# A change to a kernel

A Trainium2 kernel in raw Bass. Each change is traced through the code before it is run; then its result is given, and at the end why.

## The kernel

This version passes the check below. Parts that the changes do not touch are left out, as marked.

~~~python
from contextlib import ExitStack
import numpy as np
import concourse.bass as bass
from concourse import mybir
F32, F16, I32 = mybir.dt.float32, mybir.dt.float16, mybir.dt.int32
ALU = mybir.AluOpType
ACT = mybir.ActivationFunctionType
AX = mybir.AxisListType.X
P = 128
HEADS, HD = 16, 8
Q = 32
CH = P // Q
HPG = Q // HD
SEQ = 512
TPS = SEQ // P
EXPERTS, WIDTH = 8, 512
FC = WIDTH // P
EW = 3 * WIDTH
UNIT = 256
XS = SEQ + 2
SW = 2.0 ** 8
SA = 2.0 ** 8
SS = 2.0 ** 4
SY = 2.0 ** 6
CONST = {}
def constants(routed):
# ... lines 27 to 46 left out
    for name, a in parts.items():
        a = np.asarray(a, np.float32)
        CONST[name] = (at, a.shape[1])
        at += a.shape[1]
        out.append(a)
    return np.concatenate(out, 1)
def build(nc, nb, x, decay, per_head, maa, wT, bias, bias_rows, gateT, w1e, w3e, w2e, w1s, w3s, w2s, const, out):
    NTOK = nb * SEQ
    NT = NTOK // P
    SHARED = NTOK // UNIT
    ROUTED = 2 * NTOK // UNIT + EXPERTS - 1
    NU = SHARED + ROUTED
    NG = nb // 4
    NA = TPS * NG
    TPU = UNIT // P
    NTHR = NTOK // UNIT
    rows_in = nc.dram_tensor("sorted_rows", (ROUTED * UNIT, P), F32, kind="Internal").ap()
    rows_out = nc.dram_tensor("sorted_results", (ROUTED * UNIT, P), F32, kind="Internal").ap()
    ctx = ExitStack()
    with ctx:
        def sb(name, shape, dt=F32):
            return ctx.enter_context(nc.sbuf_tensor(name, shape, dt))
# ... lines 69 to 88 left out
        def sem(name):
            if name not in sems:
                sems[name] = ctx.enter_context(nc.semaphore(name))
            return sems[name]
        def done(instruction, name, n=1):
            instruction.then_inc(sem(name), n)
        def wait(eng, name, n):
            key = (str(eng.engine), name)
            if n > waited.get(key, 0):
                waited[key] = n
                eng.wait_ge(sem(name), n)
        cst = sb("cst", [P, const.shape[1]])
        def C(name):
            at, n = CONST[name]
            return cst[:, at:at + n]
        rows = sb("rows", [P, NT, P])
        xh = sb("xh", [P, nb * XS], F16)
        xl = sb("xl", [P, nb * XS], F16)
        wwords = sb("wwords", [P, (EXPERTS + 1) * EW])
        FREE_EXPERTS = 3
# ... lines 109 to 112 left out
        before = sb("before", [P, P], F16)
# ... lines 114 to 117 left out
        std = sb("std", [P, NT])
        rstd = sb("rstd", [P, NT])
        shift = sb("shift", [P, NT])
        gate32 = sb("gate32", [P, EXPERTS])
        gateh = sb("gateh", [P, EXPERTS], F16)
        gatel = sb("gatel", [P, EXPERTS], F16)
        psum = [ctx.enter_context(nc.psum_tensor(f"bank{i}", [P, 512], F32)) for i in range(8)]
        NXB = 3
# ... lines 126 to 134 left out
        NYB = 3
# ... lines 136 to 184 left out
        slot16 = sb("slot16", [P, HPG])
        take = carve(wwords[:, :], hidden[:, :], rows[:, :, :].rearrange("p a b -> p (a b)"),
                     stage[:, :, :].rearrange("p a b -> p (a b)"))
        r32 = take([P, 2, 512])
# ... lines 189 to 199 left out
        NUM = 3
# ... lines 201 to 217 left out
        block = ctx.enter_context(nc.Block())
        pe, act, dve, pool, sp = {}, {}, {}, {}, {}
        V, A, T, G = nc.vector, nc.scalar, nc.tensor, nc.gpsimd
        def rep(ap, n):
            return ap.unsqueeze(2).to_broadcast([ap.shape[0], ap.shape[1], n])
        def rep_mid(ap, n):
            return ap.unsqueeze(1).to_broadcast([ap.shape[0], n, ap.shape[1]])
        def sp_start():
            for b in range(nb):
                done(nc.sync.dma_start(rows[:, b * TPS:(b + 1) * TPS, :], x_rows[b]), f"x_in{b}", 16)
                if b == 0:
                    done(nc.sync.dma_start(cst[:, :], const), "const_in", 16)
                    done(nc.sync.dma_start(gate32[:, :], gateT), "gate_in", 16)
                    for dst, src in ((dec, decay), (hdc, per_head), (mx, maa), (w32, wT), (brk, bias)):
                        done(nc.sync.dma_start(dst[:], src), "small_in", 16)
        def expert_of(k):
            return (k - 1) % (EXPERTS + 1)
        def sp_weights(k):
# ... lines 236 to 239 left out
            for i, w in enumerate((w1, w3, w2)):
                dst = stage[:, s, i * WIDTH:(i + 1) * WIDTH]
                if e == EXPERTS and i < 2:
                    w = w.rearrange("n d f -> d n f")
                    dst = dst.rearrange("p (n f) -> p n f", n=8)
# ... lines 245 to 248 left out
        def sp_zero():
            wait(nc.sync, "zeros", 1)
            n = ROUTED * UNIT
            z = zero_rows
            flat = rows_in.rearrange("(p a) d -> p (a d)", p=P)
            width, at = flat.shape[1], 0
            while at < width:
                k = min(z.shape[1], width - at)
                done(nc.sync.dma_start(flat[:, at:at + k], z[:, 0:k]), "zeroed", 16)
                at += k
        zero_rows = ffn[:, 0:NT // 2, :].rearrange("p a b -> p (a b)")
        zero_dmas = -(-ROUTED * UNIT // (NT // 2 * P))
        def dve_prologue():
            wait(V, "const_in", 16)
            done(V.tensor_copy(before[:, :], C("before")), "tri")
            done(V.memset(ones16[:, :], 1.0), "tri")
            wait(V, "gate_in", 16)
            done(V.tensor_scalar(gate32[:, :], gate32[:, :], SW, None, ALU.mult), "gate_s")
            wait(V, "gate_s", 1)
            done(V.tensor_copy(gateh[:, :], gate32[:, :]), "gate_s")
            wait(V, "gate_s", 2)
            done(V.tensor_tensor(gatel[:, :], gate32[:, :], gateh[:, :], ALU.subtract), "gate_s")
        def pool_prologue():
            done(G.memset(ffn[:, 0:NT // 2, :], 0.0), "zeros")
            for t in (xh, xl):
                for b in range(nb):
                    done(G.memset(t[:, b * XS:b * XS + 2], 0.0), "zero_cols")
        def dve_stats(b):
            wait(V, f"x_in{b}", 16)
            for t in range(b * TPS, (b + 1) * TPS):
                done(V.bn_stats(stats[:, t, :], rows[:, t, :]), "bn")
            wait(V, "bn", (b + 1) * TPS)
            for t in range(b * TPS, (b + 1) * TPS):
                done(V.bn_aggr(mv[:, t, :], stats[:, t, :]), "mv")
            wait(V, "mv", (b + 1) * TPS)
            done(V.tensor_scalar(vare[:, b * TPS:(b + 1) * TPS], mv[:, b * TPS:(b + 1) * TPS, 1], 1e-5, None,
                                 ALU.add), "vare")
        def act_std(b):
            wait(A, "vare", b + 1)
            done(A.activation(std[:, b * TPS:(b + 1) * TPS], vare[:, b * TPS:(b + 1) * TPS], ACT.Sqrt), "std")
        def dve_norm(b):
            T4 = slice(b * TPS, (b + 1) * TPS)
            wait(V, "std", b + 1)
            done(V.reciprocal(rstd[:, T4], std[:, T4]), "rstd")
            wait(V, "rstd", b + 1)
            done(V.scalar_tensor_tensor(shift[:, T4], mv[:, T4, 0], -1.0, rstd[:, T4], ALU.mult, ALU.mult),
                 "shift")
        def act_norm(b):
            wait(A, "shift", b + 1)
            for t in range(b * TPS, (b + 1) * TPS):
                done(A.activation(rows[:, t, :], rows[:, t, :], ACT.Identity, bias=shift[:, t:t + 1],
                                  scale=rstd[:, t:t + 1]), "normed")
        def pe_flip(b):
            wait(T, "const_in", 16)
            wait(T, "normed", (b + 1) * TPS)
            if b >= 4:
                wait(T, "x_lo", b - 3)
            for t in range(TPS):
                i = T.transpose(psum[b % 4][:, t * P:(t + 1) * P], rows[:, b * TPS + t, :], C("ident"))
            done(i, "flipped")
        def act_flip(b):
            wait(A, "flipped", b + 1)
            done(A.copy(xh[:, b * XS + 2:(b + 1) * XS], psum[b % 4][:, :]), "x_hi")
        def dve_flip(b):
            wait(V, "x_hi", b + 1)
            done(V.tensor_tensor(xl[:, b * XS + 2:(b + 1) * XS], psum[b % 4][:, :], xh[:, b * XS + 2:(b + 1) * XS],
                                 ALU.subtract), "x_lo")
        def pe_gate(b):
            wait(T, "gate_s", 3)
            wait(T, "x_lo", b + 1)
            for t in range(TPS):
                at = b * XS + 2 + t * P
                o = psum[7][:, (b * TPS + t) * EXPERTS:(b * TPS + t + 1) * EXPERTS]
                T.matmul(o, xh[:, at:at + P], gateh[:, :], start=True, stop=False)
                T.matmul(o, xh[:, at:at + P], gatel[:, :], start=False, stop=False)
                i = T.matmul(o, xl[:, at:at + P], gateh[:, :], start=False, stop=True)
            done(i, "logits")
        def act_split_w(k):
            s, e = k % 2, expert_of(k)
            wait(A, f"w_in{s}", 48 * (k // 2 + 1))
            if FREE_EXPERTS <= e < EXPERTS:
                wait(A, "aconst_ready", 1)
                wait(A, "unit_experts", 1)
            done(A.mul(wh[:, e * EW:(e + 1) * EW], stage[:, s, :], SW), "w_hi")
        def dve_split_w(k):
            s, e = k % 2, expert_of(k)
            wait(V, "w_hi", k + 1)
            wait(V, f"w_in{s}", 48 * (k // 2 + 1))
            done(V.scalar_tensor_tensor(wl[:, e * EW:(e + 1) * EW], stage[:, s, :], SW,
                                        wh[:, e * EW:(e + 1) * EW], ALU.mult, ALU.subtract), "w_lo")
        def route_steps():
            n = [0]
            def link(i):
                n[0] += 1
                done(i, "route")
                wait(V, "route", n[0])
            rank = C("rank").unsqueeze(1).to_broadcast([P, NT, EXPERTS])
            wait(V, "logits", nb)
            link(V.tensor_copy(lg[:, :, :], psum[7][:, 0:NT * EXPERTS].rearrange("p (t e) -> p t e", e=EXPERTS)))
            yield
            cur = lg
            for k in range(2):
                link(V.tensor_reduce(top[k][:, :], cur[:, :, :], AX, ALU.max))
                yield
                link(V.tensor_tensor(ta[:, :, :], cur[:, :, :], rep(top[k][:, :], EXPERTS), ALU.is_equal))
                yield
                link(V.tensor_tensor(ta[:, :, :], ta[:, :, :], rank, ALU.mult))
                yield
                link(V.tensor_reduce(tc_[:, :], ta[:, :, :], AX, ALU.max))
                yield
                link(V.tensor_tensor(oh[k][:, :, :], rep(tc_[:, :], EXPERTS), rank, ALU.is_equal))
                yield
                if k == 0:
                    link(V.scalar_tensor_tensor(tb[:, :, :], oh[0][:, :, :], -3e38, lg[:, :, :], ALU.mult, ALU.add))
                    yield
                    cur = tb
            link(V.tensor_tensor(chosen[:, :, :], oh[0][:, :, :], oh[1][:, :, :], ALU.add))
            yield
            done(V.tensor_tensor(ta[:, :, :], lg[:, :, :], rep(top[0][:, :], EXPERTS), ALU.subtract), "shifted")
            done(V.tensor_tensor(tc_[:, :], top[1][:, :], top[0][:, :], ALU.subtract), "shifted")
            wait(V, "counts", 1)
            for e in range(EXPERTS):
                i = V.tensor_tensor_scan(
                    incl[:, e, :], C("ones").to_broadcast([P, NT]),
                    psum[7][:, 0:NT * EXPERTS].rearrange("p (t e) -> p e t", e=EXPERTS)[:, e, :],
                    0.0, ALU.mult, ALU.add)
                done(i, "scanned")
            wait(V, "scanned", EXPERTS)
            link(V.tensor_tensor(over[:, :, :], rep(incl[:, :, NT - 1], NTHR),
                                 rep_mid(C("units")[:, 0:NTHR], EXPERTS), ALU.is_gt))
            yield
            link(V.tensor_reduce(room[:, :], over[:, :, :], AX, ALU.add))
            yield
            link(V.tensor_scalar(room[:, :], room[:, :], float(UNIT), None, ALU.mult))
            yield
            link(V.tensor_tensor_scan(ends[:, :], C("ones").to_broadcast([P, EXPERTS]), room[:, :], 0.0,
                                      ALU.mult, ALU.add))
            yield
            link(V.tensor_tensor(begins[:, :], ends[:, :], room[:, :], ALU.subtract))
            yield
            link(V.tensor_tensor(eun[:, :, 1:EXPERTS], rep(C("units")[:, 0:ROUTED], EXPERTS - 1),
                                 rep_mid(begins[:, 1:EXPERTS], ROUTED), ALU.is_ge))
            yield
            link(V.tensor_reduce(eidf[:, :], eun[:, :, 1:EXPERTS], AX, ALU.add))
            yield
            done(V.tensor_copy(eid[:, :], eidf[:, :]), "unit_experts")
            tot = psum[7][:, 0:NT * EXPERTS].rearrange("p (t e) -> p t e", e=EXPERTS)
            cum = psum[6][:, 0:NT * EXPERTS].rearrange("p (t e) -> p t e", e=EXPERTS)
            link(V.tensor_tensor(posn[:, :, :], incl[:, :, :].rearrange("p e t -> p t e"), tot, ALU.subtract))
            yield
            link(V.tensor_tensor(posn[:, :, :], posn[:, :, :], cum, ALU.add))
            yield
            link(V.tensor_tensor(posn[:, :, :], posn[:, :, :], rep_mid(begins[:, :], NT), ALU.add))
            yield
            for k in range(2):
                link(V.tensor_tensor(tb[:, :, :], posn[:, :, :], oh[k][:, :, :], ALU.mult))
                yield
                link(V.tensor_reduce(posf[:, :], tb[:, :, :], AX, ALU.add))
                yield
                done(V.tensor_copy(pos[k][:, :], posf[:, :]), "places")
                wait(V, "places", k + 1)
            wait(V, "exps", 2)
            link(V.tensor_reduce(zsum[:, :], ta[:, :, :], AX, ALU.add))
            yield
            link(V.reciprocal(zsum[:, :], zsum[:, :]))
            yield
            done(V.tensor_scalar(gates[0][:, :], zsum[:, :], 0.5, None, ALU.mult), "gates")
            wait(V, "gates", 1)
            done(V.tensor_tensor(gates[1][:, :], tc_[:, :], gates[0][:, :], ALU.mult), "gates")
        steps_left = []
        def dve_route(n):
            if not steps_left:
                steps_left.append(route_steps())
            for i in range(n):
                next(steps_left[0], None)
        def act_route():
            wait(A, "shifted", 2)
            done(A.activation(ta[:, :, :], ta[:, :, :], ACT.Exp, scale=1.0 / SW), "exps")
            done(A.activation(tc_[:, :], tc_[:, :], ACT.Exp, scale=1.0 / SW), "exps")
        ROUTE_CHOSEN = 1 + 5 * 2 + 1 + 1
        def pe_route():
            wait(T, "tri", 2)
            wait(T, "route", ROUTE_CHOSEN)
            m = chosen[:, :, :].rearrange("p t e -> p (t e)")
            T.matmul(psum[6][:, 0:NT * EXPERTS], before[:, :], m, start=True, stop=True)
            done(T.matmul(psum[7][:, 0:NT * EXPERTS], ones16[:, :], m, start=True, stop=True), "counts")
        def pool_scatter():
            wait(G, "places", 2)
            wait(G, "normed", NT)
            wait(G, "zeroed", 16 * zero_dmas)
            for t in range(NT):
                for k in range(2):
                    done(G.indirect_dma_start(rows_in, bass.IndirectOffsetOnAxis(pos[k][:, t:t + 1], 0),
                                              rows[:, t, :], None), "scattered", 16)
        def routed(v):
            return v >= SHARED
        def sp_sorted(v):
            r = v - SHARED
            wait(nc.sync, "scattered", 16 * 2 * NT)
            if r >= NXB:
                wait(nc.sync, "s_flipped", r - NXB + 1)
            done(nc.sync.dma_start(srows[:, r % NXB, :, :],
                                   rows_in[r * UNIT:(r + 1) * UNIT, :].rearrange("(t p) d -> p t d", p=P)),
                 f"s_in{r % NXB}", 16)
        def pe_sorted(v):
            r = v - SHARED
            wait(T, f"s_in{r % NXB}", 16 * (r // NXB + 1))
            if r == 0:
                wait(T, "places", 2)
            if r >= 2:
                wait(T, "s_lo", r - 1)
            for t in range(TPU):
                i = T.transpose(psum[6 + r % 2][:, t * P:(t + 1) * P], srows[:, r % NXB, t, :], C("ident"))
            done(i, "s_flipped")
        def act_sorted(v):
            r = v - SHARED
            wait(A, "s_flipped", r + 1)
            if r >= NXB:
                wait(A, "up", 2 * (v - NXB + 1))
            done(A.copy(sxh[:, r % NXB, :], psum[6 + r % 2][:, 0:UNIT]), "s_hi")
        def dve_sorted(v):
            r = v - SHARED
            wait(V, "s_hi", r + 1)
            done(V.tensor_tensor(sxl[:, r % NXB, :], psum[6 + r % 2][:, 0:UNIT], sxh[:, r % NXB, :],
                                 ALU.subtract), "s_lo")
        expert_at = {}
        def weights(v, part, c):
            at = part * WIDTH + c * P
            if not routed(v):
                at += EXPERTS * EW
                return wh[:, at:at + P], wl[:, at:at + P]
            d = bass.ds(expert_at[v] + at, P)
            return wh[:, d], wl[:, d]
        def pe_up(v, h):
            i = 2 * v + h
            if v == 0:
                wait(T, "w_lo", 1)
                wait(T, "x_lo", nb)
            if routed(v):
                if h == 0:
                    wait(T, "w_lo", EXPERTS + 1)
                    wait(T, "unit_experts", 1)
                    expert_at[v] = T.value_load(eid[0:1, v - SHARED:v - SHARED + 1], min_val=0,
                                                max_val=EXPERTS - 1) * EW
                r = v - SHARED
                wait(T, "s_lo", r + 1)
                mh, ml = sxh[:, r % NXB, :], sxl[:, r % NXB, :]
# ... lines 496 to 508 left out
        def act_up(v, h):
            i = 2 * v + h
            wait(A, "up", i + 1)
            if i >= 2:
                wait(A, "gated", i - 1)
            done(A.activation(sg[:, i % 2, :], psum[2 * (i % 2)][:, :], ACT.Silu, scale=1.0 / SW), "silu")
        def dve_up(v, h):
            i = 2 * v + h
            wait(V, "silu", i + 1)
            if i >= 2:
                wait(V, "gu_lo", i - 1)
            done(V.tensor_tensor(gu[:, i % 2, :], sg[:, i % 2, :], psum[2 * (i % 2) + 1][:, :], ALU.mult), "gated")
        def act_split(v, h):
            i = 2 * v + h
            wait(A, "gated", i + 1)
            if v >= 2:
                wait(A, "down", v - 1)
            done(A.copy(guh[:, v % 2, h * 2 * UNIT:(h + 1) * 2 * UNIT], gu[:, i % 2, :]), "gu_hi")
        def dve_split(v, h):
            i = 2 * v + h
            wait(V, "gu_hi", i + 1)
            s = slice(h * 2 * UNIT, (h + 1) * 2 * UNIT)
            done(V.tensor_tensor(gul[:, v % 2, s], gu[:, i % 2, :], guh[:, v % 2, s], ALU.subtract), "gu_lo")
        def pe_down(v):
# ... lines 533 to 535 left out
            for c in range(FC):
                a, b = weights(v, 2, c)
                for t in range(TPU):
                    o = psum[4 + v % 2][:, t * P:(t + 1) * P]
                    s = slice(c * UNIT + t * P, c * UNIT + (t + 1) * P)
                    T.matmul(o, guh[:, v % 2, s], a, start=(c == 0 and t == 0), stop=False)
                    T.matmul(o, guh[:, v % 2, s], b, start=False, stop=False)
                    k = T.matmul(o, gul[:, v % 2, s], a, start=False,
                                 stop=(c == FC - 1 and t == TPU - 1))
            done(k, "down")
        def act_down(v):
            wait(A, "down", v + 1)
            src = psum[4 + v % 2][:, 0:UNIT]
            if not routed(v):
                if v == 0:
                    wait(A, "zeroed", 16 * zero_dmas)
                done(A.mul(ffn[:, v * TPU:(v + 1) * TPU, :].rearrange("p t d -> p (t d)"), src,
                           0.5 / 8 / SW / SW), "y_out")
            else:
                r = v - SHARED
                if r >= NYB:
                    wait(A, f"y_stored{r % NYB}", 16 * (r // NYB))
                done(A.mul(ybuf[:, r % NYB, :, :].rearrange("p t d -> p (t d)"), src, 1.0 / SW / SW), "y_out")
        def sp_down(v):
            r = v - SHARED
            if r >= 0:
                wait(nc.sync, "y_out", v + 1)
                done(nc.sync.dma_start(rows_out[r * UNIT:(r + 1) * UNIT, :].rearrange("(t p) d -> p t d", p=P),
                                       ybuf[:, r % NYB, :, :]), f"y_stored{r % NYB}", 16)
        def act_aconst():
            wait(A, "small_in", 80)
            done(A.activation(rate[:, :], dec[:, :], ACT.Exp), "rates")
            done(A.activation(rates[:, :], hdc[:, 0:HEADS], ACT.Exp), "rates")
            wait(A, "rates", 5)
            done(A.activation(wmat[:, :, :], wtmp[:, :, :], ACT.Exp, scale=-1.0), "decays")
            done(A.activation(wk[:, :].rearrange("p (h n) -> p h n", n=HD), rep(rates[:, :], HD), ACT.Exp,
                              scale=C("to_end")), "decays")
            done(A.activation(wb0[:, :], C("step"), ACT.Exp, scale=nrate[:, :]), "decays")
            done(A.activation(ws[:, :], rate[:, :], ACT.Exp, scale=-float(Q)), "decays")
        def dve_aconst():
            n = [0]
            def link(i):
                n[0] += 1
                done(i, "aconst")
                wait(V, "aconst", n[0])
            wait(V, "small_in", 80)
            wait(V, "rates", 2)
            done(V.tensor_scalar(rate[:, :], rate[:, :], 200.0, None, ALU.min), "rates")
            done(V.tensor_scalar(rates[:, :], rates[:, :], 200.0, None, ALU.min), "rates")
            wait(V, "rates", 4)
            link(V.tensor_scalar(nrate[:, :], rate[:, :], -1.0, None, ALU.mult))
            done(V.tensor_tensor(wtmp[:, :, :], rep(rates[:, :], Q), rep_mid(C("gap"), HEADS), ALU.mult), "rates")
            wait(V, "decays", 4)
            link(V.tensor_tensor(wmat[:, :, :], wmat[:, :, :], rep_mid(C("later"), HEADS), ALU.mult))
            link(V.tensor_tensor(wtmp[:, :, :], rep(hdc[:, HEADS:2 * HEADS], Q), rep_mid(C("same"), HEADS), ALU.mult))
            link(V.tensor_tensor(wmat[:, :, :], wmat[:, :, :], wtmp[:, :, :], ALU.add))
            link(V.tensor_scalar(wb[:, :], wb0[:, :], SY / SS / SW, None, ALU.mult))
            link(V.tensor_scalar(omx[:, :], mx[:, :], -1.0, 1.0, ALU.mult, ALU.add))
            for i in range(3):
                link(V.tensor_scalar(ws32[:, i, :], w32[:, i, :], omx[:, i:i + 1], SW, ALU.mult, ALU.mult))
                link(V.tensor_scalar(ws32[:, 3 + i, :], w32[:, i, :], mx[:, i:i + 1], SW, ALU.mult, ALU.mult))
            link(V.tensor_scalar(ws32[:, 6, :], w32[:, 3, :], SW, None, ALU.mult))
            link(V.tensor_copy(wph[:, :, :], ws32[:, :, :]))
            link(V.tensor_tensor(wpl[:, :, :], ws32[:, :, :], wph[:, :, :], ALU.subtract))
            link(V.tensor_scalar(brs[:, :], brk[:, :], SW, None, ALU.mult))
            link(V.tensor_scalar(brm[:, :], C("slot"), brs[:, 0:1], None, ALU.mult))
            wait(V, "bias_in", 32)
            link(V.tensor_scalar(bro[0:2, :], bro[0:2, :], SW, None, ALU.mult))
            link(V.tensor_copy(brh[0:2, :], bro[0:2, :]))
            link(V.tensor_tensor(brl[0:2, :], bro[0:2, :], brh[0:2, :], ALU.subtract))
            link(V.memset(brw[:, :], 0.0))
            link(V.tensor_scalar(bro[0:2, :], brh[0:2, :], C("ident")[0:2, 0:1], None, ALU.mult))
            link(V.scalar_tensor_tensor(brw[0:2, :], brl[0:2, :], C("ident")[0:2, 1:2], bro[0:2, :],
                                        ALU.mult, ALU.add))
            link(V.tensor_copy(f2[:, :], C("first2")))
            done(V.tensor_copy(f2y[:, :], C("first2y")), "aconst_ready")
        def dve_state0():
            wait(V, "down", NU)
            done(V.memset(st[:, :, :, :], 0.0), "ready")
        def sp_bias():
            for i in range(2):
                done(nc.sync.dma_start(bro[i:i + 1, :], bias_rows), "bias_in", 16)
        def where(u):
            return u // NG, u % NG
        def cols(t, g, shift):
            def of(tt):
                v = t[:, 4 * g * XS:4 * (g + 1) * XS].rearrange("p (b s) -> p b s", s=XS)
                return v[:, :, 2 + tt * P - shift:2 + (tt + 1) * P - shift]
            return of
        PR, KV, PK, PO = 0, (1, 2), 3, 4
        proj_order = []
        def prow(u, k):
            return proj_order.index((u, k))
        def wait_left(eng, n):
            u, k = proj_order[n]
            if k in (PR, PK):
                wait(eng, "r32" if k == PR else "k32", u + 1)
            else:
                wait(eng, "proj_free", sum(kk not in (PR, PK) for _, kk in proj_order[:n + 1]))
        def pe_proj(u, k):
            tt, g = where(u)
            n = prow(u, k)
            o = psum[n % 2]
            if n >= 2:
                wait_left(T, n - 2)
            if u == 0 and k == 0:
                wait(T, "ready", 1)
                wait(T, "zero_cols", 2 * nb)
                wait(T, "aconst_ready", 1)
            if k not in KV:
                i = 0
                for shift in range(2):
                    mh, ml = cols(xh, g, shift)(tt), cols(xl, g, shift)(tt)
                    wsl = 3 * shift + (k == PK)
                    for a, m in ((wph, mh), (wph, ml), (wpl, mh)):
                        j = T.matmul(o[:, :], a[:, wsl, :], m, start=(i == 0), stop=(i == 5))
                        i += 1
            else:
                for s in range(2):
# ... lines 655 to 657 left out
                    i = 0
                    for shift in range(2):
                        ch, cl = cols(xh, g, shift)(tt)[:, b, :], cols(xl, g, shift)(tt)[:, b, :]
                        for a, m in ((ch, wph), (ch, wpl), (cl, wph)):
                            j = T.matmul(oo, a, m[:, 3 * shift + 1:3 * shift + 3, :].rearrange("p a d -> p (a d)"),
                                         start=False, stop=(i == 5))
                            i += 1
# ... lines 665 to 689 left out
        def act_mask(u, q):
            s = u % 2
            done(A.mul(rm[:, s, q, :], r32[:, s, :], C("slot")[:, q:q + 1]), "rmask")
        def dve_proj1(u, k):
            n = prow(u, k)
            if k in KV:
                i = KV.index(k)
                wait(V, "proj", n + 1)
                if u >= 1:
                    wait(V, "kt_lo", 2 * u + i - 1)
                v3 = psum[n % 2][:, :].rearrange("p (s c) -> p s c", s=2)
                done(V.tensor_tensor(kt[:, i, :, :], v3[:, :, 0:P], rep_mid(wk[:, :], 2), ALU.mult), "kdec")
# ... lines 702 to 718 left out
        def of_step(j):
            return j // 4, j % 4, j // 4 % NG
        def last_step(j):
            u, c, _ = of_step(j)
            return j - 1 if c else 4 * (u - NG) + 3
        def version(j):
            u, c, _ = of_step(j)
            return (4 * where(u)[0] + c) % 2
        def pe_inter(j):
            u, c, g = of_step(j)
            if c == 0 and u >= 1:
                wait(T, "yint", u)
            wait(T, "state_lo", j + 1)
            wait(T, "r_lo", u + 1)
            for b in range(4):
                o = psum[7][:, b * P + c * Q:b * P + (c + 1) * Q]
                S = slice(b * P, (b + 1) * P)
                R = slice(b * P + c * Q, b * P + (c + 1) * Q)
# ... lines 737 to 740 left out
        def pe_update(j):
            u, c, g = of_step(j)
            wait(T, "kt_lo", 2 * u + 2)
            if j >= 1:
                wait(T, "um", j)
            R = slice(c * Q, (c + 1) * Q)
            for b in range(4):
                o = psum[6][:, b * P:(b + 1) * P]
                T.matmul(o, kth[R, u % 2, b, :], vh[R, u % 2, b, :], start=True, stop=False)
                T.matmul(o, kth[R, u % 2, b, :], vl[R, u % 2, b, :], start=False, stop=False)
                k = T.matmul(o, ktl[R, u % 2, b, :], vh[R, u % 2, b, :], start=False, stop=True)
            done(k, "upd")
        def dve_update(j):
            wait(V, "upd", j + 1)
            if j >= NUM:
                wait(V, "state", j - NUM + 1)
            done(V.tensor_tensor(um[:, j % NUM, :].rearrange("p (b d) -> p b d", b=4),
                                 psum[6][:, :].rearrange("p (b d) -> p b d", b=4),
                                 rep_mid(C("head"), 4), ALU.mult), "um")
        def dve_state(j):
            u, c, g = of_step(j)
            wait(V, "um", j + 1)
            if last_step(j) >= 0:
                wait(V, "state", last_step(j) + 1)
                wait(V, "state_lo", last_step(j) + 1)
            a = version(j)
            done(V.scalar_tensor_tensor(st[:, g, 1 - a, :], st[:, g, a, :], ws[:, 0:1], um[:, j % NUM, :],
                                        ALU.mult, ALU.add), "state")
        def act_state(j):
            u, c, g = of_step(j)
            if last_step(j) >= 0:
                wait(A, "state", last_step(j) + 1)
            else:
                wait(A, "ready", 1)
            if j >= 2:
                wait(A, "inter", j - 1)
            done(A.copy(sh[:, j % 2, :], st[:, g, version(j), :]), "state_hi")
        def pool_state(j):
            u, c, g = of_step(j)
            wait(G, "state_hi", j + 1)
            done(G.tensor_tensor(sl[:, j % 2, :], st[:, g, version(j), :], sh[:, j % 2, :], ALU.subtract),
                 "state_lo")
        def pe_local_av(u, b):
# ... lines 784 to 786 left out
            for g in range(CH):
                if u < NA:
# ... lines 789 to 793 left out
                    R = slice(g * Q, (g + 1) * Q)
                    wait(T, "local", 4 * i + g)
                    for c in range(CH):
                        X = slice(b * P + c * Q, b * P + (c + 1) * Q)
# ... lines 798 to 800 left out
                if n >= 0:
# ... lines 802 to 806 left out
                    R = slice(c * Q, (c + 1) * Q)
                    wait(T, "av", 4 * n + c)
                    for m in range(CH):
                        M, N = slice(m * Q, (m + 1) * Q), slice(m * P, (m + 1) * P)
# ... lines 811 to 813 left out
        def dve_local(u, b):
            i = 4 * u + b
            wait(V, "local", 4 * (i + 1))
            if i >= 2:
                wait(V, "av", 4 * (i - 1))
            done(V.tensor_tensor(a32[:, i % 2, :], psum[2 + i % 2][:, :],
                                 wmat[:, :, :].rearrange("p h i -> p (h i)"), ALU.mult), "a_dec")
        def act_av(u, b):
            i = 4 * u + b
            wait(A, "av", 4 * (i + 1))
            if u >= 2:
                wait(A, "y32", u - 1)
            y4 = psum[4 + i % 2][:, :].rearrange("p (c q i) -> p c q i", c=CH, q=HPG)
            done(A.mul(yacc[:, u % 2, b, :].rearrange("p (c i) -> p c i", c=CH), y4[:, :, 0, :],
                       C("slot_y")[:, 0:1]), "ysel0")
        def dve_av(u, b):
            i = 4 * u + b
            wait(V, "ysel0", i + 1)
            y4 = psum[4 + i % 2][:, :].rearrange("p (c q i) -> p c q i", c=CH, q=HPG)
            acc = yacc[:, u % 2, b, :].rearrange("p (c i) -> p c i", c=CH)
            for q in range(1, HPG):
                m = C("slot_y")[:, q:q + 1]
                if q > 1:
                    wait(V, "ysel", 3 * i + q - 1)
                done(V.scalar_tensor_tensor(acc, y4[:, :, q, :], m, acc, ALU.mult, ALU.add), "ysel")
        def dve_join1(u):
            s = u % 2
            wait(V, "inter", 4 * (u + 1))
            done(V.tensor_tensor(yint[:, s, :].rearrange("p (a i) -> p a i", i=Q),
                                 psum[7][:, :].rearrange("p (a i) -> p a i", i=Q),
                                 rep_mid(wb[:, :], 16), ALU.mult), "yint")
        def dve_join2(u):
            s = u % 2
            wait(V, "yint", u + 1)
            wait(V, "ysel", 12 * (u + 1))
            if u >= 2:
                wait(V, "y_lo", u - 1)
            done(V.tensor_tensor(y32[:, s, :], yint[:, s, :], yacc[:, s, :, :].rearrange("p b d -> p (b d)"),
                                 ALU.add), "y32")
        def act_join(u):
            s = u % 2
            wait(A, "y32", u + 1)
            if u >= 2:
                wait(A, "proj", prow(u - 2, PO) + 1)
            done(A.copy(yh[:, s, :], y32[:, s, :]), "y_hi")
        def dve_join3(u):
            s = u % 2
            wait(V, "y_hi", u + 1)
            done(V.tensor_tensor(yl[:, s, :], y32[:, s, :], yh[:, s, :], ALU.subtract), "y_lo")
        def pe_out(u):
            s, n = u % 2, prow(u, PO)
            wait(T, "y_lo", u + 1)
            wait_left(T, n - 2)
            for b in range(4):
                o = psum[n % 2][:, b * P:(b + 1) * P]
                D = slice(b * P, (b + 1) * P)
                T.matmul(o, f2y[:, :], brw[:, 2 * P:3 * P], start=True, stop=False)
                T.matmul(o, yh[:, s, D], wph[:, 6, :], start=False, stop=False)
                T.matmul(o, yh[:, s, D], wpl[:, 6, :], start=False, stop=False)
                k = T.matmul(o, yl[:, s, D], wph[:, 6, :], start=False, stop=True)
            done(k, "proj")
        def tile(u, b):
            tt, g = where(u)
            return (4 * g + b) * TPS + tt
        def sp_fetch(u):
            tt, g = where(u)
            wait(nc.sync, "down", NU)
            if u >= 2:
                wait(nc.sync, "res", u - 1)
            done(nc.sync.dma_start(xin[:, u % 2, :, :], x_unit[g, tt]), f"x_again{u % 2}", 16)
        def pool_fetch(u, b):
            if u == 0 and b == 0:
                wait(G, "down", NU)
                for i in range(NYB):
                    wait(G, f"y_stored{i}", 16 * len(range(i, ROUTED, NYB)))
            if u >= 2:
                wait(G, "moe", 4 * (u - 1))
            t = tile(u, b)
            for k in range(2):
                done(G.indirect_dma_start(picked[k][:, u % 2, b, :], None, rows_out,
                                          bass.IndirectOffsetOnAxis(pos[k][:, t:t + 1], 0)),
                     f"picked{u % 2}", 16)
        def pool_moe(u, part):
            s = u % 2
            tt, g = where(u)
            def of_unit(a):
                v = a[:, 4 * g * TPS:4 * (g + 1) * TPS]
                if len(a.shape) == 2:
                    return v.rearrange("p (b t) -> p b t", t=TPS)[:, :, tt]
                return v.rearrange("p (b t) d -> p b t d", t=TPS)[:, :, tt, :]
            p0, p1, m = picked[0][:, s, :, :], picked[1][:, s, :, :], mo[:, s, :, :]
            if part == 0:
                wait(G, f"picked{s}", 16 * 8 * (u // 2 + 1))
                wait(G, "y_out", SHARED)
                wait(G, "gates", 2)
                i = G.tensor_tensor(p0, p0, rep(of_unit(gates[0]), P), ALU.mult)
            elif part == 1:
                i = G.tensor_tensor(p1, p1, rep(of_unit(gates[1]), P), ALU.mult)
            elif part == 2:
                if u >= 2:
                    wait(G, "moe_silu", u - 1)
                wait(G, "moe", 4 * u + 1)
                i = G.tensor_tensor(m, p0, of_unit(ffn), ALU.add)
            else:
                wait(G, "moe", 4 * u + 3)
                i = G.tensor_tensor(m, m, p1, ALU.add)
            done(i, "moe")
        def act_moe(u):
            s = u % 2
            wait(A, "moe", 4 * (u + 1))
            if u >= 2:
                wait(A, "res", u - 1)
            done(A.activation(gt[:, s, :], mo[:, s, :, :].rearrange("p b d -> p (b d)"), ACT.Silu), "moe_silu")
        def dve_end(u):
            s, n = u % 2, prow(u, PO)
            wait(V, "proj", n + 1)
            wait(V, "moe_silu", u + 1)
            if u >= 2:
                wait(V, f"stored{s}", 16 * (u // 2))
            done(V.scalar_tensor_tensor(res[:, s, :], psum[n % 2][:, :], 1.0 / SY / SW, gt[:, s, :],
                                        ALU.mult, ALU.mult), "proj_free")
            wait_left(V, n)
            wait(V, f"x_again{s}", 16 * (u // 2 + 1))
            done(V.tensor_tensor(res[:, s, :], res[:, s, :], xin[:, s, :, :].rearrange("p b d -> p (b d)"),
                                 ALU.add), "res")
        def sp_end(u):
            tt, g = where(u)
            wait(nc.sync, "res", u + 1)
            done(nc.sync.dma_start(out_unit[g, tt], res[:, u % 2, :].rearrange("p (b d) -> p b d", b=4)),
                 f"stored{u % 2}", 16)
        stages = {
            "start": dict(sp=sp_start, dve=dve_prologue, pool=pool_prologue),
            "bias": dict(sp=sp_bias),
            "weights_in": dict(sp=sp_weights),
            "zero": dict(sp=sp_zero),
            "stats": dict(dve=dve_stats, act=act_std),
            "norm": dict(dve=dve_norm, act=act_norm),
            "flip": dict(pe=pe_flip, act=act_flip),
            "flip2": dict(dve=dve_flip),
            "gate": dict(pe=pe_gate),
            "split_w": dict(act=act_split_w, dve=dve_split_w),
            "route": dict(dve=dve_route),
            "count": dict(pe=pe_route),
            "exps": dict(act=act_route),
            "scatter": dict(pool=pool_scatter),
            "aconst": dict(act=act_aconst, dve=dve_aconst),
            "sorted_in": dict(sp=sp_sorted),
            "sorted": dict(pe=pe_sorted, act=act_sorted, dve=dve_sorted),
            "up": dict(pe=pe_up, act=act_up, dve=dve_up),
            "split": dict(act=act_split, dve=dve_split),
            "down": dict(pe=pe_down, act=act_down, sp=sp_down),
            "state0": dict(dve=dve_state0),
            "proj": dict(pe=pe_proj, act=act_proj, dve=dve_proj1),
            "proj2": dict(dve=dve_proj2),
            "mask": dict(act=act_mask),
            "inter": dict(pe=pe_inter),
            "update": dict(pe=pe_update),
            "own_blocks": dict(dve=dve_update),
            "state": dict(dve=dve_state),
            "state_parts": dict(act=act_state, pool=pool_state),
            "products": dict(pe=pe_local_av),
            "local": dict(dve=dve_local),
            "av": dict(act=act_av, dve=dve_av),
            "join_state": dict(dve=dve_join1),
            "join": dict(dve=dve_join2, act=act_join),
            "join2": dict(dve=dve_join3),
            "out": dict(pe=pe_out),
            "x_again": dict(sp=sp_fetch),
            "fetch": dict(pool=pool_fetch),
            "moe": dict(pool=pool_moe),
            "gating": dict(act=act_moe),
            "end": dict(dve=dve_end, sp=sp_end),
        }
        plan = [("start",), ("bias",), ("weights_in", 0), ("weights_in", 1), ("zero",)]
        for b in range(nb + 2):
            if b < nb:
                plan.append(("stats", b))
            if 1 <= b <= nb:
                plan += [("norm", b - 1), ("flip", b - 1)]
            if b >= 2:
                plan += [("flip2", b - 2), ("gate", b - 2)]
        plan += [("split_w", 0), ("weights_in", 2)]
        plan += [("route", ROUTE_CHOSEN + 2), ("count",), ("exps",)]
        split = 1
        for v in range(NU + 1):
            if v < NU:
                if routed(v):
                    for w in range(v + 2, v + 3) if v > SHARED else range(v, v + 3):
                        if w < NU:
                            plan.append(("sorted_in", w))
                    for w in range(v + 1, v + 2) if v > SHARED else range(v, v + 2):
                        if w < NU:
                            plan.append(("sorted", w))
                for h in range(2):
                    plan += [("up", v, h), ("split", v, h)]
                    if v < 3:
                        plan.append(("route", 8))
                if v == 3:
                    plan += [("scatter",), ("aconst",)]
                if v >= 4 and split <= EXPERTS:
                    plan.append(("split_w", split))
                    if split + 2 <= EXPERTS:
                        plan.append(("weights_in", split + 2))
                    split += 1
            if v > 0:
                plan.append(("down", v - 1))
        assert split == EXPERTS + 1
        def proj(u, k):
            proj_order.append((u, k))
            return ("proj", u, k)
        plan += [("state0",), ("x_again", 0)]
        for k in range(4):
            plan += [proj(0, k), ("proj2", 0, k), ("mask", 0, k)]
        plan += [("state_parts", 0), ("update", 0), ("own_blocks", 0), ("update", 1), ("own_blocks", 1)]
        plan += [("fetch", 0, b) for b in range(4)]
        NJ = 4 * NA
        for u in range(NA + 1):
            for i in range(4 if u < NA else 3):
                j = 4 * u + i
                now, more = u < NA, u + 1 < NA
                if now:
                    plan += [("inter", j), ("state", j)]
                    if i == 3:
                        plan.append(("join_state", u))
                    if j + 1 < NJ:
                        plan.append(("state_parts", j + 1))
                    plan.append(("moe", u, i))
                if more:
                    plan += [proj(u + 1, i), ("fetch", u + 1, i)]
                    if i == 0:
                        plan.append(("x_again", u + 1))
                if i == 2 and u > 0:
                    proj_order.append((u - 1, PO))
                    plan.append(("out", u - 1))
                if now or i == 0:
                    plan.append(("products", u, i))
                if now and j + 2 < NJ:
                    plan.append(("update", j + 2))
                if more:
                    plan += [("proj2", u + 1, i), ("mask", u + 1, i)]
                if now:
                    plan.append(("local", u, i))
                if i == 2 and u > 0:
                    plan.append(("end", u - 1))
                if now and j + 2 < NJ:
                    plan.append(("own_blocks", j + 2))
                last = (u, i - 1) if i else (u - 1, 3)
                if 0 <= last[0] < NA:
                    plan.append(("av", *last))
                if i == 0 and u > 0:
                    plan += [("join", u - 1), ("gating", u - 1)]
                if i == 1 and u > 0:
                    plan.append(("join2", u - 1))
        def run(kind):
            for name, *args in plan:
                if kind in stages[name]:
                    stages[name][kind](*args)
        @block.sync
        def _(e):
            run("sp")
            for s in range(2):
                e.wait_ge(sem(f"stored{s}"), 16 * len(range(s, NA, 2)))
        @block.gpsimd
        def _(e):
            run("pool")
        @block.scalar
        def _(e):
            run("act")
        @block.vector
        def _(e):
            run("dve")
        @block.tensor
        def _(e):
            run("pe")
def kernel(**inputs):
# ... lines 1089 to 1091 left out
    x = np.ascontiguousarray(a["attn_x"])
    nb = x.shape[0]
    arrays = {
        "x": x,
# ... lines 1096 to 1103 left out
        "w1s": a["ffn_w1_s"], "w3s": a["ffn_w3_s"], "w2s": a["ffn_w2_s"],
        "const": constants(2 * nb * SEQ // UNIT + EXPERTS - 1),
    }
    arrays = {k: np.ascontiguousarray(v) for k, v in arrays.items()}
    nc = bacc.Bacc("TRN2", target_bir_lowering=False, num_devices=1)
    aps = {k: nc.dram_tensor(k, v.shape, mybir.dt.from_np(v.dtype), kind="ExternalInput").ap()
           for k, v in arrays.items()}
    out = nc.dram_tensor("out", x.shape, F32, kind="ExternalOutput").ap()
    build(nc, nb, *[aps[k] for k in arrays], out)
    return run_bass_kernel_spmd(nc, [arrays], core_ids=[0]).results[0]["out"]
~~~

## The check

Each version is built for the chip and then run in the instruction-level simulator with its race detector on. The run must end, and the outputs must be finite and agree with the reference within bounds. A version can fail by a data race, a semaphore race, a deadlock, NaN or inf, wrong values, a read of memory that it has not written, or a refusal by the build. The simulator fills memory that was never written with NaN and refuses most reads of bytes that still belong to an earlier tile. The race detector takes semaphore waits and drains, with what follows from them, as order. Queue order serves between TensorE's matmuls and transposes, except in the row-tile case below; on another engine it does not order a compute instruction's write after an earlier compute instruction's read, whatever the distance. It also counts as data races, when nothing orders them, two engines on one PSUM bank and 32-partition quadrant, reads included; two matmuls from different row tiles of one tiling mode into one bank and quadrant; and two Pool instructions in which different Q7 cores both read or both write the same 16 partitions, the cores being counted from each operand's start partition. A wait on an engine's compute instruction covers its earlier compute instructions. Most reads of SBUF or PSUM bytes last written under another tensor's name are refused, padding included.

## Change 1, to the kernel above

~~~diff
--- before.py
+++ after.py
@@ -295,12 +295,18 @@
                  "shift")
         def act_norm(b):
             wait(A, "shift", b + 1)
-            for t in range(b * TPS, (b + 1) * TPS):
+            for t in range(b * TPS, b * TPS + TPS // 2):
                 done(A.activation(rows[:, t, :], rows[:, t, :], ACT.Identity, bias=shift[:, t:t + 1],
-                                  scale=rstd[:, t:t + 1]), "normed")
+                                  scale=rstd[:, t:t + 1]), "normed_a")
+        def pool_norm(b):
+            wait(G, "shift", b + 1)
+            for t in range(b * TPS + TPS // 2, (b + 1) * TPS):
+                done(G.tensor_scalar(rows[:, t, :], rows[:, t, :], rstd[:, t:t + 1], shift[:, t:t + 1],
+                                     ALU.mult, ALU.add), "normed_g")
         def pe_flip(b):
             wait(T, "const_in", 16)
-            wait(T, "normed", (b + 1) * TPS)
+            wait(T, "normed_a", (b + 1) * TPS // 2)
+            wait(T, "normed_g", (b + 1) * TPS // 2)
             if b >= 4:
                 wait(T, "x_lo", b - 3)
             for t in range(TPS):
@@ -415,12 +421,12 @@
             done(V.tensor_scalar(gates[0][:, :], zsum[:, :], 0.5, None, ALU.mult), "gates")
             wait(V, "gates", 1)
             done(V.tensor_tensor(gates[1][:, :], tc_[:, :], gates[0][:, :], ALU.mult), "gates")
-        steps_left = []
-        def dve_route(n):
-            if not steps_left:
-                steps_left.append(route_steps())
+        running = {}
+        def dve_steps(steps, n):
+            if steps not in running:
+                running[steps] = steps()
             for i in range(n):
-                next(steps_left[0], None)
+                next(running[steps], None)
         def act_route():
             wait(A, "shifted", 2)
             done(A.activation(ta[:, :, :], ta[:, :, :], ACT.Exp, scale=1.0 / SW), "exps")
@@ -434,7 +440,8 @@
             done(T.matmul(psum[7][:, 0:NT * EXPERTS], ones16[:, :], m, start=True, stop=True), "counts")
         def pool_scatter():
             wait(G, "places", 2)
-            wait(G, "normed", NT)
+            wait(G, "normed_a", NT // 2)
+            wait(G, "normed_g", NT // 2)
             wait(G, "zeroed", 16 * zero_dmas)
             for t in range(NT):
                 for k in range(2):
@@ -572,7 +579,7 @@
                               scale=C("to_end")), "decays")
             done(A.activation(wb0[:, :], C("step"), ACT.Exp, scale=nrate[:, :]), "decays")
             done(A.activation(ws[:, :], rate[:, :], ACT.Exp, scale=-float(Q)), "decays")
-        def dve_aconst():
+        def aconst_steps():
             n = [0]
             def link(i):
                 n[0] += 1
@@ -584,30 +591,50 @@
             done(V.tensor_scalar(rates[:, :], rates[:, :], 200.0, None, ALU.min), "rates")
             wait(V, "rates", 4)
             link(V.tensor_scalar(nrate[:, :], rate[:, :], -1.0, None, ALU.mult))
+            yield
             done(V.tensor_tensor(wtmp[:, :, :], rep(rates[:, :], Q), rep_mid(C("gap"), HEADS), ALU.mult), "rates")
             wait(V, "decays", 4)
             link(V.tensor_tensor(wmat[:, :, :], wmat[:, :, :], rep_mid(C("later"), HEADS), ALU.mult))
+            yield
             link(V.tensor_tensor(wtmp[:, :, :], rep(hdc[:, HEADS:2 * HEADS], Q), rep_mid(C("same"), HEADS), ALU.mult))
+            yield
             link(V.tensor_tensor(wmat[:, :, :], wmat[:, :, :], wtmp[:, :, :], ALU.add))
+            yield
             link(V.tensor_scalar(wb[:, :], wb0[:, :], SY / SS / SW, None, ALU.mult))
+            yield
             link(V.tensor_scalar(omx[:, :], mx[:, :], -1.0, 1.0, ALU.mult, ALU.add))
+            yield
             for i in range(3):
                 link(V.tensor_scalar(ws32[:, i, :], w32[:, i, :], omx[:, i:i + 1], SW, ALU.mult, ALU.mult))
+                yield
                 link(V.tensor_scalar(ws32[:, 3 + i, :], w32[:, i, :], mx[:, i:i + 1], SW, ALU.mult, ALU.mult))
+                yield
             link(V.tensor_scalar(ws32[:, 6, :], w32[:, 3, :], SW, None, ALU.mult))
+            yield
             link(V.tensor_copy(wph[:, :, :], ws32[:, :, :]))
+            yield
             link(V.tensor_tensor(wpl[:, :, :], ws32[:, :, :], wph[:, :, :], ALU.subtract))
+            yield
             link(V.tensor_scalar(brs[:, :], brk[:, :], SW, None, ALU.mult))
+            yield
             link(V.tensor_scalar(brm[:, :], C("slot"), brs[:, 0:1], None, ALU.mult))
+            yield
             wait(V, "bias_in", 32)
             link(V.tensor_scalar(bro[0:2, :], bro[0:2, :], SW, None, ALU.mult))
+            yield
             link(V.tensor_copy(brh[0:2, :], bro[0:2, :]))
+            yield
             link(V.tensor_tensor(brl[0:2, :], bro[0:2, :], brh[0:2, :], ALU.subtract))
+            yield
             link(V.memset(brw[:, :], 0.0))
+            yield
             link(V.tensor_scalar(bro[0:2, :], brh[0:2, :], C("ident")[0:2, 0:1], None, ALU.mult))
+            yield
             link(V.scalar_tensor_tensor(brw[0:2, :], brl[0:2, :], C("ident")[0:2, 1:2], bro[0:2, :],
                                         ALU.mult, ALU.add))
+            yield
             link(V.tensor_copy(f2[:, :], C("first2")))
+            yield
             done(V.tensor_copy(f2y[:, :], C("first2y")), "aconst_ready")
         def dve_state0():
             wait(V, "down", NU)
@@ -947,16 +974,17 @@
             "weights_in": dict(sp=sp_weights),
             "zero": dict(sp=sp_zero),
             "stats": dict(dve=dve_stats, act=act_std),
-            "norm": dict(dve=dve_norm, act=act_norm),
+            "norm": dict(dve=dve_norm, act=act_norm, pool=pool_norm),
             "flip": dict(pe=pe_flip, act=act_flip),
             "flip2": dict(dve=dve_flip),
             "gate": dict(pe=pe_gate),
             "split_w": dict(act=act_split_w, dve=dve_split_w),
-            "route": dict(dve=dve_route),
+            "route": dict(dve=lambda n: dve_steps(route_steps, n)),
             "count": dict(pe=pe_route),
             "exps": dict(act=act_route),
             "scatter": dict(pool=pool_scatter),
-            "aconst": dict(act=act_aconst, dve=dve_aconst),
+            "aconst": dict(dve=lambda n: dve_steps(aconst_steps, n)),
+            "decays": dict(act=act_aconst),
             "sorted_in": dict(sp=sp_sorted),
             "sorted": dict(pe=pe_sorted, act=act_sorted, dve=dve_sorted),
             "up": dict(pe=pe_up, act=act_up, dve=dve_up),
@@ -985,14 +1013,17 @@
             "end": dict(dve=dve_end, sp=sp_end),
         }
         plan = [("start",), ("bias",), ("weights_in", 0), ("weights_in", 1), ("zero",)]
-        for b in range(nb + 2):
+        for b in range(nb + 3):
             if b < nb:
                 plan.append(("stats", b))
             if 1 <= b <= nb:
-                plan += [("norm", b - 1), ("flip", b - 1)]
-            if b >= 2:
-                plan += [("flip2", b - 2), ("gate", b - 2)]
-        plan += [("split_w", 0), ("weights_in", 2)]
+                plan.append(("norm", b - 1))
+            if 2 <= b < nb + 2:
+                plan.append(("flip", b - 2))
+            if b >= 3:
+                plan += [("flip2", b - 3), ("gate", b - 3)]
+            if b == nb // 2:
+                plan += [("split_w", 0), ("weights_in", 2)]
         plan += [("route", ROUTE_CHOSEN + 2), ("count",), ("exps",)]
         split = 1
         for v in range(NU + 1):
@@ -1009,8 +1040,10 @@
                     if v < 3:
                         plan.append(("route", 8))
                 if v == 3:
-                    plan += [("scatter",), ("aconst",)]
-                if v >= 4 and split <= EXPERTS:
+                    plan += [("scatter",), ("aconst", 2), ("decays",)]
+                if 4 <= v < SHARED:
+                    plan.append(("aconst", 4))
+                if v >= 4 and v % 3 == 1 and split <= EXPERTS:
                     plan.append(("split_w", split))
                     if split + 2 <= EXPERTS:
                         plan.append(("weights_in", split + 2))
~~~

### Trace

1. Hunks in order.
- `act_norm` keeps t = 4b, 4b+1 and signals `normed_a`. New `pool_norm` does t = 4b+2, 4b+3 in `rows` and signals `normed_g`.
- `pe_flip` and `pool_scatter` wait on both names.
- `dve_route` becomes `dve_steps`, with one generator per function in `running`.
- `dve_aconst` becomes `aconst_steps`, with a yield after each `link`. The ACT half becomes stage `decays`.
- The prologue loop runs nb+3 trips, with `flip` one trip later and `flip2`/`gate` one trip later. `split_w` 0 and `weights_in` 2 move to trip nb//2.
- At v = 3 the plan has `aconst` 2 and `decays`. For 4 <= v < SHARED it has `aconst` 4. `split_w` for experts runs only where v % 3 == 1.

2. Legality of `G.tensor_scalar(rows[:, t, :], rows[:, t, :], rstd..., shift..., mult, add)`. All operands are fp32 in SBUF. The Trainium skill's GPSIMD page bars PSUM, and no operand is there. The pointer scalars share a dtype. The value is rows*rstd + shift, which is what ACT computes with scale and bias.

3. Who orders Pool's read and write of `rows`? `wait(G, "shift", b + 1)`: DVE signals `shift` after `wait(V, "rstd", b+1)`, so `rstd` has landed. Before that DVE waited on `x_in{b}` and on `bn` (b+1)*TPS, so the load is complete and the bn_stats reads are done. ACT writes t = 4b, 4b+1 and Pool 4b+2, 4b+3, so the bytes are disjoint. Between two Pool norms, different columns are written and both cover the same partitions with the same core split. Pool's neighbours before it are memsets of `ffn`, `xh` and `xl`, which are other tensors.

4. Counts. `(b + 1) * TPS // 2` is 2 at b = 0, 8 at b = 3 and 2nb at the last. ACT and Pool each add 2 per b. `pool_scatter` uses NT//2 = 2nb on both names, which covers every row. No printed wait on the old `normed` remains. One that stayed in an omitted line would block; `pe_up` is partly omitted, but it has no evident use for that name.

5. Prologue order. On trip b: DVE runs stats(b), norm(b-1), flip2(b-3). ACT runs std(b), norm(b-1), flip(b-2). PE runs flip(b-2), gate(b-3). Can PE reuse a bank too soon? flip(4) on trip 6 writes psum[0] after `x_lo` 1, signalled by flip2(0) on trip 3. flip(f) waits for flip2(f-4), made on trip f-1, before trip f+2. That wait also covers ACT's read, since flip2 waits on `x_hi`. On the last trips, b = nb+1 gives flip(nb-1) and b = nb+2 gives flip2(nb-1) and gate(nb-1). All nb are done before `wait(V, "logits", nb)`. No cycle appears.

6. `split_w` 0 at trip nb//2. `expert_of(0)` = (-1) % 9 = 8, so the FREE_EXPERTS guard does not apply. ACT waits `w_in0` 48, and DVE waits `w_hi` 1 and `w_in0` 48. The loads are queued before `zero`. ACT reaches the stage after flip(nb//2-2), which needs nothing behind it. Do the `wh`/`wl` columns of expert 8 share bytes with `stats`, `mv` or `vare`, which are now still live? Their definitions are omitted, as are the views, so this cannot be formed. The printed guard places reused bytes in experts 3 to 7 only. `sp_weights` has its slot wait omitted. In the printed part, slot 0's earlier content is read by split_w(0), and `weights_in` 2 still follows it in the plan.

7. Generators. `running[steps]` is keyed by the function, so route and aconst keep separate state. Route: 15 steps, then 8 twice per v for v = 0, 1, 2, which is 48 more. Route needs about 30, so it ends by v = 1, before aconst starts.

8. Aconst handshake. The first `next` does the `small_in` and `rates` 2 waits, two min ops (`rates` 3, 4) and nrate. The second writes wtmp (`rates` 5) and waits `decays` 4. ACT in `decays` issues two Exps (`rates` 1, 2), waits 5, then issues four Exps. DVE blocks inside `aconst` 2 until ACT gets to `decays`. ACT's earlier work, act_split(3,1), needs `gated` 8, which DVE signalled earlier in its queue. No cycle.

9. How many steps? Links: nrate, later, same, add, wb, omx make 6; the loop adds 6, giving 12; ws32[6], wph, wpl, brs, brm give 17; bro, brh, brl, memset, bro, brw, f2 give 24. The final copy runs in the 25th `next`. After v = 3 there are 2, and after v = 4..9 there are 6, 10, 14, 18, 22, 26. So `aconst_ready` is issued at v = 9 if SHARED > 9.

10. Guarded experts. `act_split_w` waits `aconst_ready` for e >= 3, so from k = 4. Splits k = 1..8 fall at v = 4, 7, 10, 13, 16, 19, 22, 25. k = 4 at v = 13 comes after v = 9, so there is no cycle. k = 1 and k = 2 (experts 0, 1) now run between aconst steps. Do they overwrite aconst temporaries? `FREE_EXPERTS = 3` and the guard say the shared bytes begin at expert 3. k = 3 (expert 2) is at v = 10.

11. Does the slower splitting reach the routed units in time? `pe_up` at v = SHARED waits `w_lo` 9, which split_w(8) signals at v = 25. ACT's act_up(SHARED) waits for that `up`. If SHARED <= 25, ACT would sit in act_up before its split_w(8), a cycle. SHARED = nb*512/256 = 2nb, and nb comes from the omitted input shape.

12. Bounds on nb. psum[7] holds NT*EXPERTS = 32nb columns, at most 512, so nb <= 16. NG = nb//4 wants a multiple of 4. The passing kernel put split_w(8) at v = 11, so SHARED >= 12, which leaves nb = 8, 12 or 16. With nb = 16, SHARED = 32, and 25 < 32 closes it. With nb = 8 or 12 (SHARED 16 or 24) it deadlocks. The reuse of `wwords`, `rows` and `stage` through `carve`, plus the reload of x into `xin`, fits large tensors: at nb = 16, rows alone takes 32 KiB per partition, and xh and xl take about 32 KiB together. That is indirect evidence for nb = 16, not proof.

13. With SHARED = 32: `weights_in` 8 is issued with split 6 at v = 19, ahead of `sorted_in` 32..34 on SP. NU = 32+71 = 103, so `assert split == EXPERTS + 1` holds. DVE waits for split_w(8) at v = 25 depend on ACT at the same plan place and on the slot loads. PE passes `w_lo` 9 at v = 32, and later waits on `unit_experts` are long met.

14. The scatter's DMAs and the phases from `state0` on are unchanged. The Pool queue at v = 3 has finished all of its norms. `proj` waits `aconst_ready`, met at v = 9. The change adds one net semaphore name and no buffer.

15. Weighing. The new Pool access to `rows` is the riskiest printed one, and `wait(G, "shift", b + 1)` with the `normed_g` waits closes it. What remains is the expert spacing, which deadlocks only if SHARED <= 25, and the omitted placement of the statistics tensors. The signs favour 32 shared units, so a pass is forecast, with a deadlock as the main alternative.

Verdict before the run: it passes the check (chance of passing: 77 in 100).

### Result

The version passed the check.

## Why change 1 passed

A near version deadlocked:

~~~text
DeadlockException: Deadlock detected!
simulate(): machine quiescent with 51 timeline(s) still parked — deadlock:
  core 0 I-1709: parked on SemWait { wait: SyncWait { sync_type: semaphore, id: 161, ant_name: Some("gated"), wait_mode: sem_ge_imm, wait_value: Some(3), wait_reg: None }, receive_overhead_ns: 8 }
  core 0 I-4086: parked on SemWait { wait: SyncWait { sync_type: semaphore, id: 163, ant_name: Some("rates"), wait_mode: sem_ge_imm, wait_value: Some(2), wait_reg: None }, receive_overhead_ns: 7 }
[cut]
~~~

From that version to this one:

~~~diff
--- before.py
+++ after.py
@@ -1041,6 +1041,6 @@
                         plan.append(("route", 8))
                 if v == 3:
-                    plan += [("scatter",), ("decays",)]
-                if v < SHARED:
+                    plan += [("scatter",), ("aconst", 2), ("decays",)]
+                if 4 <= v < SHARED:
                     plan.append(("aconst", 4))
                 if v >= 4 and v % 3 == 1 and split <= EXPERTS:
~~~

It most easily breaks in the handshake between DVE and ACT over `rates`. The first `next` of `aconst_steps` waits `wait(V, "rates", 2)`, which only `act_aconst` can meet, in stage `decays`. This version puts `("aconst", 2), ("decays",)` side by side at v = 3. ACT gets there after `act_split(3, 1)`, which needs `gated` 8, and DVE issues that before its own wait.

The count 2 matters as well. The second `next` issues the `wtmp` product (`rates` 5), which ACT awaits before the four Exps that meet `wait(V, "decays", 4)`.

The near version had `if v < SHARED: plan.append(("aconst", 4))`, so DVE started aconst at v = 0, while `decays` stayed at v = 3. DVE parked on `rates` 2. ACT went on to `act_split(1, 0)`, whose i = 2 waits `gated` 3, an increment that sits behind DVE's parked wait. Those are the two parked waits in the message. The rule comes from the code and the message: a queue stopped at a wait issues nothing behind it.

The second risk is the wider `split_w` spacing. `split_w` 8 now falls at v = 25, so SHARED must be above 25, and SHARED comes from an input shape that is not printed.

On a chip. No chip run of this version is shown, and a pass in the simulator leaves that open.

The trace in hindsight. The forecast was right. Step 8 decided it: "DVE blocks inside `aconst` 2 until ACT gets to `decays`", closed by `gated` 8 being signalled earlier. Steps 9 to 11 and 13 recount correctly: 24 links and a 25th `next`, `aconst_ready` at v = 9, `split_w` 8 at v = 25, NU = 103.



Step 12 rested on the unprinted input shape and inferred nb = 16. The pass settles that SHARED exceeds 25, which with 32·nb ≤ 512 and nb a multiple of 4 gives 16. Its deadlock for nb = 8 or 12 is not run. Step 6 rested on omitted definitions; the pass closes its doubt about `wh`/`wl` bytes for this checker only.

To carry over. When a block that handshakes with another engine is cut into plan steps, check for each wait that the partner's stage can be reached without work queued behind that wait, and that enough steps run before the partner's own wait.
